# A change to a kernel

A Trainium2 kernel in raw Bass. Each change is traced through the code before it is run; then its result is given, and at the end why.

## The inputs

From the reference program:

~~~python
kernel_name = 'mk_conv_preact_d2_conv_nhwc256_r2_291665'
_drawn_inputs = setup_inputs
def setup_inputs(seed: int=0):
    np.random.seed(seed)
    _w = jnp.asarray
    def _rec_inputs():
        import jax
        import jax.numpy as jnp
        _gk = jax.random.key(seed)
        x = 7.22e-05 + 1 * jax.random.normal(jax.random.fold_in(_gk, 1), (32, 32, 32, 128), jnp.float32)
        return x
    x = _rec_inputs()
    def _L0_conv_setup():
        import jax, jax.numpy as jnp
        import numpy as np
        B, V, H, CIN, S = (32, 32, 32, 128, 128)
        key = jax.random.key(seed)
        k1, k2 = jax.random.split(key)
        x = jax.random.normal(k1, (B, V, H, CIN), dtype=jnp.float32)
        accumulators = jax.random.uniform(k2, (V, H, CIN, S), dtype=jnp.float32, minval=0.1, maxval=1.1)
        return {'x': x, 'accumulators': accumulators}
    _L0_conv_all = _L0_conv_setup()
    _L0_conv_in = {k: v for k, v in _L0_conv_all.items() if k in ('accumulators',)}
    del _L0_conv_all
    def _L1_conv_setup():
        import jax, jax.numpy as jnp
        import numpy as np
        NEG_SLOPE = 0.01
        LN_EPS = 1e-05
        L2_EPS = 1e-12
        key = jax.random.key(seed)
        ks = jax.random.split(key, 8)
        B, T, N, C = (16, 32, 32, 128)
        local_feat = jax.random.normal(ks[0], (B, T, N, C), dtype=jnp.float32)
        global_feat = jax.random.normal(ks[1], (B, C), dtype=jnp.float32)
        pos = jax.random.normal(ks[2], (B, T * N, 3), dtype=jnp.float32)
        adj_w = jax.random.normal(ks[3], (C, C), dtype=jnp.float32) * (1.0 / np.sqrt(C))
        affine_w = jax.random.normal(ks[4], (C, C), dtype=jnp.float32) * np.sqrt(2.0 / C)
        affine_b = jnp.zeros((C,), dtype=jnp.float32)
        ln_g = jnp.ones((C,), dtype=jnp.float32)
        ln_b = jnp.zeros((C,), dtype=jnp.float32)
        return {'local_feat': local_feat, 'global_feat': global_feat, 'pos': pos, 'adj_w': adj_w, 'affine_w': affine_w, 'affine_b': affine_b, 'ln_g': ln_g, 'ln_b': ln_b}
    _L1_conv_all = _L1_conv_setup()
    _L1_conv_in = {k: v for k, v in _L1_conv_all.items() if k in ('global_feat', 'pos', 'adj_w', 'affine_w', 'affine_b', 'ln_g', 'ln_b')}
    del _L1_conv_all
    return {'x': x, 'L0_conv_accumulators': _L0_conv_in['accumulators'], 'L1_conv_global_feat': _L1_conv_in['global_feat'], 'L1_conv_pos': _L1_conv_in['pos'], 'L1_conv_adj_w': _L1_conv_in['adj_w'], 'L1_conv_affine_w': _L1_conv_in['affine_w'], 'L1_conv_affine_b': _L1_conv_in['affine_b'], 'L1_conv_ln_g': _L1_conv_in['ln_g'], 'L1_conv_ln_b': _L1_conv_in['ln_b']}
def setup_inputs(seed=0):
    import zlib
    import numpy as np
    out = dict(_drawn_inputs(seed))
    spreads = {'L1_conv_affine_b': (0.0, 0.1), 'L1_conv_ln_g': (1.0, 0.2), 'L1_conv_ln_b': (0.0, 0.1)}
    factors = {}
    for name, (base, spread) in spreads.items():
        noise = np.random.default_rng([zlib.crc32(name.encode()), seed]).standard_normal(out[name].shape)
        drawn = base * np.exp(spread * noise) if base else spread * noise
        out[name] = jnp.asarray(drawn.astype(out[name].dtype))
    for name, factor in factors.items():
        out[name] = (out[name] * factor).astype(out[name].dtype)
    return out
~~~

## The kernel

This version passes the check below. Parts that the changes do not touch are left out, as marked.

~~~python
from contextlib import ExitStack
import concourse.bass as bass
import numpy as np
from concourse import mybir
F32 = mybir.dt.float32
F32R = mybir.dt.float32r
I32 = mybir.dt.int32
ALU = mybir.AluOpType
ACT = mybir.ActivationFunctionType
AX = mybir.AxisListType
P = 128
B = 32
NPOS = 1024
C = 128
G = 32
GC = C // G
GN_EPS, LN_EPS, NORM_MIN, SLOPE, SHARP = 1e-5, 1e-5, 1e-12, 0.01, 5.0
# ... lines 18 to 29 left out
NS = 12
TT = NPOS // P
HW = NPOS // 2
HT = TT // 2
# ... lines 34 to 39 stand in the diff
def casts_before(g):
    return (g // UN) * len(CAST) + sum(k < g % UN for k in CAST)
def build(nc, x, acc, adj_w, aff_w, aff_b, ln_g, ln_b, out):
    ctx = ExitStack()
    with ctx:
        def sem(name):
            return ctx.enter_context(nc.semaphore(name))
        def sb(name, shape, dt=F32, c=ctx):
            return c.enter_context(nc.sbuf_tensor(name, shape, dt))
        X = sb("X", [P, B, NPOS])
        ident = sb("ident", [P, P])
        Ac = sb("Ac", [P, C])
        b1 = sb("b1", [P, C])
        Bm = sb("Bm", [P, C])
        Dm = sb("Dm", [P, 32])
        ones = sb("ones", [P, 32])
# ... lines 56 to 61 stand in the diff
        l0 = ExitStack()
        Wt = sb("Wt", [P, WS, CP, C], c=l0)
        LL = sb("LL", [P, 2, 2, CJ * C], c=l0)
# ... lines 65 to 72 left out
        squares = sb("squares", [P, C], c=tmp)
# ... lines 74 to 84 left out
        tmp.close()
# ... lines 86 to 103 stand in the diff
        qy = sb("qy", [P, QH], c=l1)
        qa = sb("qa", [P, QH], c=l1)
# ... lines 106 to 111 stand in the diff
        SETUP = PS[:, 7, :]
        SL = [PS[:, i, :] for i in range(RING)]
        OO = [PS[:, i, :] for i in (4, 5)]
        W0, W1 = PS[:, 6, :], PS[:, 7, :]
        params_loaded = sem("params_loaded")
        consts_made = sem("consts_made")
        setup_steps = sem("setup_steps")
# ... lines 119 to 125 left out
        stat_steps = sem("stat_steps")
# ... lines 127 to 130 left out
        logs_ready = sem("logs_ready")
# ... lines 132 to 137 stand in the diff
        n2_clamped = sem("n2_clamped")
# ... lines 139 to 141 left out
        nT_ready = sem("nT_ready")
        nTh_ready = sem("nTh_ready")
        nTl_ready = sem("nTl_ready")
        queries_made = sem("queries_made")
# ... lines 146 to 152 stand in the diff
        weights_ready = sem("weights_ready")
        weights_cast = sem("weights_cast")
# ... lines 155 to 167 stand in the diff
        stored = sem("stored")
        g_pe = sem("g_pe")
        g_act = sem("g_act")
        g_dve = sem("g_dve")
# ... lines 172 to 174 left out
        def half(e):
# ... lines 176 to 181 stand in the diff
        GD_PREP, GA_PREP, GP_PREP = 18, 3, 5
        GD_FIN, GA_FIN, GP_FIN = 9, 2, 2
        GD = GD_PREP + TT * GD_TILE + 2 * GD_FIN
        GA = GA_PREP + TT * GA_TILE + 2 * GA_FIN
# ... lines 186 to 188 left out
        def _(sp):
# ... lines 190 to 197 left out
            for ch in range(NCH):
                if ch >= WS:
# ... lines 200 to 227 stand in the diff
                    sp.wait_ge(g_dve, b * GD + 5)
                    for q in range(Q):
                        sp.dma_start(SQ[:, q * QR:(q + 1) * QR], broadcast(n2y[32 * q:32 * q + 1, :])).then_inc(g_dma, 16)
# ... lines 231 to 247 left out
        def _(pool):
# ... lines 249 to 272 left out
            def difference(c):
                pool.wait_ge(logs_ready, c + 1)
                pool.tensor_tensor(LL[:, c % 2, 0, :], LL[:, c % 2, 0, :], LL[:, c % 2, 1, :], ALU.subtract)\
                    .then_inc(diff_ready, 1)
# ... lines 277 to 311 stand in the diff
                attention()
            with pool.Else():
                pool.wait_ge(stat_steps, 2 * NS)
        @block.scalar
        def _(act):
# ... lines 317 to 324 left out
            def exps(g, images):
                for b in images:
                    act.activation(ET[:, g % 2, b, :], X[:, b, g * GP:(g + 1) * GP], ACT.Exp,
                                   bias=NB[:, b:b + 1], scale=RS[:, b:b + 1]).then_inc(exps_ready, 1)
# ... lines 329 to 338 left out
            for c in range(NCH):
# ... lines 340 to 343 left out
                    exps(g + 1, range(i * per, (i + 1) * per))
# ... lines 345 to 354 stand in the diff
                act.activation(n2a[:, :], n2x[:, :], ACT.Ln).then_inc(n2_roots, 1)
                act.wait_ge(n2_roots, 2 * b + 1)
                if b:
                    act.wait_ge(rn_loaded, 64 * b)
# ... lines 359 to 376 stand in the diff
                sl = SL[g % RING]
                act.wait_ge(logits_ready, g + 1)
                if k not in CAST:
                    if g >= RING:
                        act.wait_ge(attended, g - RING + 1)
                    act.activation(Ph[:, g % RING, :], sl, ACT.Exp, scale=SHARP)
                act.activation(sl, sl, ACT.Exp, scale=SHARP).then_inc(weights_ready, 1)
# ... lines 384 to 440 stand in the diff
                        act.wait_ge(g_pe, p + (at + 1))
                        act.activation(qa[:, :], W1[:, 0:QH], ACT.Ln).then_inc(g_act, 1)
                        act.wait_ge(g_act, a + (GA_PREP + TT * GA_TILE + e * GA_FIN + 1))
                        act.activation(qy[:, :], qa[:, :], ACT.Exp, scale=-0.5).then_inc(g_act, 1)
# ... lines 445 to 451 left out
        def _(dve):
# ... lines 453 to 462 left out
            dve.tensor_copy(Ac[:, :], SETUP[:, 0:C]).then_inc(setup_steps, 1)
            dve.tensor_copy(b1[:, :], SETUP[:, C:2 * C]).then_inc(setup_steps, 1)
# ... lines 465 to 470 stand in the diff
            def piece(turn, m, b):
                w = NPOS // PIECES[turn]
                return dve.bn_stats(st[:, b, m, :], X[:, b, m * w:(m + 1) * w])
# ... lines 474 to 531 left out
                done = piece(1, PIECES[1] - 1, b)
# ... lines 533 to 547 stand in the diff
                                         op1=ALU.mult).then_inc(n2_steps, 1)
# ... lines 549 to 551 left out
                dve.scalar_tensor_tensor(out=n2y[:, :], in0=n2a[:, :], scalar=1.5, in1=n2y[:, :], op0=ALU.add,
                                         op1=ALU.mult).then_inc(n2_steps, 1)
            def queries_lower(b, e):
# ... lines 555 to 568 stand in the diff
                dve.wait_ge(weights_ready, g + 1)
                if g >= RING:
                    dve.wait_ge(attended, g - RING + 1)
# ... lines 572 to 574 left out
                dve.tensor_tensor(Pl[:, r, :], SL[r], Ph[:, r, :].bitcast(F32), ALU.subtract)\
# ... lines 576 to 647 stand in the diff
                    dve.wait_ge(g_act, a + 3)
                    dve.scalar_tensor_tensor(out=n2a[:, :], in0=n2x[:, :], scalar=-0.5, in1=n2y[:, :], op0=ALU.mult,
# ... lines 650 to 652 left out
                    step(4)
# ... lines 654 to 664 stand in the diff
                        dve.tensor_copy(uTh[:, e, :], w).then_inc(g_dve, 1)
                        step(9 + 2 * e)
                        dve.tensor_tensor(uTl[:, e, :], w, uTh[:, e, :].bitcast(F32), ALU.subtract).then_inc(g_dve, 1)
# ... lines 668 to 677 left out
                    for t in range(TT):
                        at, pt = GD_PREP + t * GD_TILE, GP_PREP + t * GP_TILE
                        dve.wait_ge(g_pe, p + (pt + 1))
                        dve.reduce_max(gmx[:, :], PS[:, 0:2, :].rearrange("p a c -> p (a c)"), AX.X).then_inc(g_dve, 1)
# ... lines 682 to 688 stand in the diff
                        if e:
                            dve.wait_ge(g_dma, b * GM + 16 * (2 * Q + 1))
                        dve.tensor_copy(Op[:, :], OO[e]).then_inc(g_dve, 1)
# ... lines 692 to 707 left out
                        dve.scalar_tensor_tensor(out=F[:, :], in0=F[:, :], scalar=SLOPE, in1=F[:, :], op0=ALU.mult,
                                                 op1=ALU.max).then_inc(g_dve, 1)
# ... lines 710 to 720 stand in the diff
                general()
        @block.tensor
        def _(pe):
# ... lines 724 to 758 left out
            def transposes(c):
# ... lines 760 to 763 left out
                for j in range(CJ):
                    last = pe.transpose(TR[u][:, j * C:(j + 1) * C], LL[:, u, 0, j * C:(j + 1) * C], ident[:, :])
# ... lines 766 to 774 left out
            def three(out_, lh, ll, rh, rl, start=True, stop=True):
# ... lines 776 to 789 stand in the diff
                for t in range(HT):
                    last = pe.matmul(w[:, t * C:(t + 1) * C], z[:, (e * HT + t) * C:(e * HT + t + 1) * C], Ac[:, :],
                                     start=True, stop=True)
                return last
# ... lines 794 to 819 stand in the diff
                if m == 0:
                    pe.wait_ge(uTl_ready, 2 * b + e + 1)
# ... lines 822 to 825 left out
                three(SL[g % RING], nTh[:, b % 2, t], nTl[:, b % 2, t], uTh[:, u, :], uTl[:, u, :])\
                    .then_inc(logits_ready, 1)
            def attend(g):
# ... lines 829 to 890 stand in the diff
# ... lines 891 to 894 left out
                        for i in (0, 1):
                            last = three(SL[i], uTh[:, e, n], uTl[:, e, n], nTh[:, 0, half(i)], nTl[:, 0, half(i)])
                        last.then_inc(g_pe, 1)
                        pe.wait_ge(g_act, a + (GA_PREP + t + 1))
                        if t:
# ... lines 900 to 911 stand in the diff
                        last.then_inc(g_pe, 1)
# ... lines 913 to 919 stand in the diff
# ... lines 920 to 945 left out
~~~

## The check

Each version is built for the chip and then run in the instruction-level simulator with its race detector on. The run must end, and the outputs must be finite and agree with the reference within bounds. A version can fail by a data race, a semaphore race, a deadlock, NaN or inf, wrong values, a read of memory that it has not written, or a refusal by the build. The simulator fills memory that was never written with NaN and refuses most reads of bytes that still belong to an earlier tile.

## Change 1, to the kernel above

~~~diff
--- before.py
+++ after.py
@@ -34,6 +34,9 @@
 UN = 2 * TT
 RING = 4
 LAG = 4
+PAIRS = 3
+AWAY = 5
+BACK = 9
 CAST = (3, 7, 11, 14)
 QR = NPOS // Q
 QH = HW // Q
@@ -56,6 +59,7 @@
         Whi = sb("Whi", [P, C], F32R)
         Wlo = sb("Wlo", [P, C], F32R)
         lbc = sb("lbc", [P, 1])
+        lb01 = sb("lb01", [P, 1])
         RS = sb("RS", [P, B])
         NB = sb("NB", [P, B])
         flag = sb("flag", [1, 1], I32)
@@ -86,18 +90,17 @@
         ET = sb("ET", [P, 2, B, GP], c=l0)
         l0.close()
         l1 = ExitStack()
-        ZB = sb("ZB", [P, 2, NPOS], c=l1)
+        ZB = sb("ZB", [P, NPOS], c=l1)
         SQ = sb("SQ", [P, NPOS], c=l1)
         nTh = sb("nTh", [P, 2, NPOS], F32R, l1)
         nTl = sb("nTl", [P, 2, NPOS], F32R, l1)
         uTh = sb("uTh", [P, 3, HW], F32R, l1)
         uTl = sb("uTl", [P, 3, HW], F32R, l1)
-        hh = sb("hh", [P, 3, HT, C], F32R, l1)
-        hl = sb("hl", [P, 3, HT, C], F32R, l1)
+        hh = sb("hh", [P, 4, HT, C], F32R, l1)
+        hl = sb("hl", [P, 4, HT, C], F32R, l1)
         Ph = sb("Ph", [P, RING, HW], F32R, l1)
         Pl = sb("Pl", [P, RING, HW], F32R, l1)
-        Op = sb("Op", [P, HW], c=l1)
-        F = sb("F", [P, HW], c=l1)
+        OpF = sb("OpF", [P, 2, HW], c=l1)
         n2x = sb("n2x", [P, QR], c=l1)
         n2y = sb("n2y", [P, QR], c=l1)
         n2a = sb("n2a", [P, QR], c=l1)
@@ -106,6 +109,13 @@
         gmx = sb("gmx", [P, 1], c=l1)
         gnm = sb("gnm", [P, 1], c=l1)
         l1.close()
+        room = [X[:, B - AWAY + i, :] for i in range(AWAY)]
+        ZT = [ZB[:, :], room[0]]
+        pairs = [OpF[:, :, :]] + [r.rearrange("p (t c) -> p t c", t=2) for r in room[1:PAIRS]]
+        hf = room[3].rearrange("p (e c) -> p e c", e=2)
+        qys = [qy[:, :], room[4][:, 0:QH]]
+        Op, F = OpF[:, 0, :], OpF[:, 1, :]
+        GT = OpF[:, :, :].rearrange("p t c -> p (t c)")
         PS = ctx.enter_context(nc.psum_tensor("PS", [P, 8, 512], F32))
         TR = [PS[:, i, :] for i in (4, 5)]
         MISC = PS[:, 6, :]
@@ -132,6 +142,8 @@
         diff_ready = sem("diff_ready")
         transposed = sem("transposed")
         x_added = sem("x_added")
+        spilled = [sem(f"spilled{i}") for i in range(AWAY)]
+        returned = sem("returned")
         z_ready = sem("z_ready")
         sq_ready = sem("sq_ready")
         n2_made = sem("n2_made")
@@ -146,7 +158,7 @@
         uTh_ready = sem("uTh_ready")
         uTl_ready = sem("uTl_ready")
         values_made = sem("values_made")
-        biased = sem("biased")
+        hf_ready = sem("hf_ready")
         hh_ready = sem("hh_ready")
         hl_ready = sem("hl_ready")
         logits_ready = sem("logits_ready")
@@ -155,13 +167,12 @@
         weights_split = sem("weights_split")
         attended = sem("attended")
         output_taken = sem("output_taken")
-        osq_ready = sem("osq_ready")
         q_made = sem("q_made")
         q_roots = sem("q_roots")
         q_steps = sem("q_steps")
-        rq_loaded = sem("rq_loaded")
+        rq_loaded = [sem(f"rq_loaded{e}") for e in (0, 1)]
+        output_scaled = sem("output_scaled")
         y_made = sem("y_made")
-        y_scaled = sem("y_scaled")
         y_shifted = sem("y_shifted")
         leaky_done = sem("leaky_done")
         residual_added = sem("residual_added")
@@ -176,6 +187,14 @@
             return slice(e * HW, (e + 1) * HW)
         def uslot(b, e):
             return e * (1 + b % 2)
+        def hslot(b, e):
+            return 2 * (b % 2) + e
+        def place(b):
+            return b if b < B - AWAY else b - (B - AWAY)
+        def out_of(n):
+            return pairs[n % PAIRS][:, 0, :]
+        def fac_of(n):
+            return pairs[n % PAIRS][:, 1, :]
         def broadcast(row):
             return row.unsqueeze(1).broadcast_to([1, P, row.shape[-1]])
         GD_TILE, GA_TILE, GP_TILE = 3, 1, 3
@@ -200,28 +219,43 @@
                     sp.wait_ge(products_ready, ch - WS + 1)
                 sp.dma_start(Wt[:, ch % WS, :, :], acc[ch, :, :].rearrange("k (i s) -> k i s", s=C))\
                     .then_inc(weights_loaded[ch % WS], 16)
+            def spill(i):
+                sp.dma_start(out[B - AWAY + i, :, :], room[i]).then_inc(spilled[i], 16)
             def load_rn(b):
                 sp.wait_ge(n2_steps, 3 * (b + 1))
+                if b:
+                    sp.wait_ge(nTl_ready, b)
                 for q in range(Q):
                     sp.dma_start(SQ[:, q * QR:(q + 1) * QR], broadcast(n2y[32 * q:32 * q + 1, :])).then_inc(rn_loaded, 16)
             def load_rq(b, e):
-                sp.wait_ge(q_steps, 3 * (2 * b + e + 1))
+                n = 2 * b + e
+                sp.wait_ge(q_steps, 3 * (n + 1))
                 for q in range(Q):
-                    sp.dma_start(F[:, q * QH:(q + 1) * QH], broadcast(qy[32 * q:32 * q + 1, :])).then_inc(rq_loaded, 16)
+                    sp.dma_start(fac_of(n)[:, q * QH:(q + 1) * QH],
+                                 broadcast(qys[e][32 * q:32 * q + 1, :])).then_inc(rq_loaded[e], 16)
             def store(b, e):
                 sp.wait_ge(residual_added, 2 * b + e + 1)
-                sp.dma_start(out[b, :, half(e)], X[:, b, half(e)]).then_inc(stored, 16)
+                sp.dma_start(out[b, :, half(e)], X[:, place(b), half(e)]).then_inc(stored, 16)
+            def bring_back(i):
+                sp.dma_start(X[:, i, :], out[B - AWAY + i, :, :]).then_inc(returned, 16)
             def attention():
-                for b in range(-2, B + 1):
-                    if b >= 1:
-                        store(b - 1, 0)
+                sp.wait_ge(stat_steps, 2 * NS)
+                for i in range(AWAY):
+                    spill(i)
+                for b in range(-2, B + 2):
+                    if b >= 2:
+                        store(b - 2, 0)
+                        store(b - 2, 1)
+                    if b == BACK:
+                        sp.wait_ge(stored, 16 * 2 * (BACK - 1))
+                        for i in range(AWAY):
+                            sp.wait_ge(spilled[i], 16)
+                            bring_back(i)
+                    if 1 <= b <= B:
+                        load_rq(b - 1, 0)
                         load_rq(b - 1, 1)
                     if b + 2 < B:
                         load_rn(b + 2)
-                    if b >= 1:
-                        store(b - 1, 1)
-                    if 0 <= b < B:
-                        load_rq(b, 0)
                 sp.wait_ge(stored, 16 * 2 * B)
             def general():
                 with sp.Fori(0, B) as b:
@@ -277,35 +311,43 @@
             for c in range(NCH):
                 difference(c)
             def unit_tokens(b):
-                if b:
-                    pool.wait_ge(values_made, 2 * b)
                 pool.wait_ge(z_ready, b + 1)
                 pool.wait_ge(rn_loaded, 64 * (b + 1))
-                pool.tensor_tensor(ZB[:, (b - 1) % 2, :], ZB[:, b % 2, :], SQ[:, :], ALU.mult).then_inc(nT_ready, 1)
+                pool.tensor_tensor(SQ[:, :], ZT[b % 2], SQ[:, :], ALU.mult).then_inc(nT_ready, 1)
             def tokens_lower(b):
                 pool.wait_ge(nTh_ready, b + 1)
-                pool.tensor_tensor(nTl[:, b % 2, :], ZB[:, (b - 1) % 2, :], nTh[:, b % 2, :].bitcast(F32),
+                pool.tensor_tensor(nTl[:, b % 2, :], SQ[:, :], nTh[:, b % 2, :].bitcast(F32),
                                    ALU.subtract).then_inc(nTl_ready, 1)
-            def output_squares(b, e):
-                pool.wait_ge(output_taken, 2 * b + e + 1)
-                if 2 * b + e:
-                    pool.wait_ge(residual_added, 2 * b + e)
-                pool.tensor_tensor(F[:, :], Op[:, :], Op[:, :], ALU.mult).then_inc(osq_ready, 1)
+            def values_lower(b, e):
+                pool.wait_ge(hh_ready, 2 * b + e + 1)
+                s = hslot(b, e)
+                pool.tensor_tensor(hl[:, s, :, :].rearrange("p t c -> p (t c)"), hf[:, e, :],
+                                   hh[:, s, :, :].rearrange("p t c -> p (t c)").bitcast(F32), ALU.subtract)\
+                    .then_inc(hl_ready, 1)
+            def scale_output(b, e):
+                n = 2 * b + e
+                pool.wait_ge(rq_loaded[e], 64 * (b + 1))
+                pool.tensor_tensor(fac_of(n), out_of(n), fac_of(n), ALU.mult).then_inc(output_scaled, 1)
             def add_residual(b, e):
-                pool.wait_ge(leaky_done, 2 * b + e + 1)
-                xv = X[:, b, half(e)]
-                pool.tensor_tensor(xv, xv, F[:, :], ALU.add).then_inc(residual_added, 1)
+                n = 2 * b + e
+                pool.wait_ge(leaky_done, n + 1)
+                xv = X[:, place(b), half(e)]
+                pool.tensor_tensor(xv, xv, out_of(n), ALU.add).then_inc(residual_added, 1)
             def attention():
-                for b in range(-1, B + 1):
+                for b in range(-1, B + 2):
+                    if b >= 2:
+                        add_residual(b - 2, 0)
                     if b + 1 < B:
                         unit_tokens(b + 1)
+                    if b >= 2:
+                        add_residual(b - 2, 1)
+                    if b + 1 < B:
+                        values_lower(b + 1, 0)
                         tokens_lower(b + 1)
-                    if b >= 1:
-                        add_residual(b - 1, 0)
-                        output_squares(b - 1, 1)
-                        add_residual(b - 1, 1)
-                    if 0 <= b < B:
-                        output_squares(b, 0)
+                        values_lower(b + 1, 1)
+                    if 1 <= b <= B:
+                        scale_output(b - 1, 0)
+                        scale_output(b - 1, 1)
             pool.wait_ge(flag_ready, 1)
             bounded = pool.value_load(flag[0:1, 0:1], min_val=0, max_val=1)
             with pool.If(bounded == 1):
@@ -345,10 +387,16 @@
                 logs(c)
             roots(1)
             def token_squares(b):
-                act.wait_ge(stat_steps, 2 * NS)
-                if b:
-                    act.wait_ge(nT_ready, b)
-                act.activation(SQ[:, :], X[:, b, :], ACT.Square, bias=NB[:, b:b + 1], scale=RS[:, b:b + 1])\
+                if b < 2:
+                    act.wait_ge(stat_steps, 2 * NS)
+                    if b:
+                        act.wait_ge(spilled[0], 16)
+                else:
+                    act.wait_ge(nT_ready, b - 1)
+                    act.wait_ge(values_made, 2 * (b - 1))
+                if b == B - AWAY:
+                    act.wait_ge(returned, 16 * AWAY)
+                act.activation(ZT[b % 2], X[:, place(b), :], ACT.Square, bias=NB[:, b:b + 1], scale=RS[:, b:b + 1])\
                     .then_inc(sq_ready, 1)
             def norm_roots(b):
                 act.wait_ge(n2_clamped, b + 1)
@@ -359,18 +407,17 @@
                 act.activation(n2y[:, :], n2a[:, :], ACT.Exp, scale=-0.5).then_inc(n2_roots, 1)
             def tokens_upper(b):
                 act.wait_ge(nT_ready, b + 1)
-                act.activation(nTh[:, b % 2, :], ZB[:, (b - 1) % 2, :], ACT.Copy).then_inc(nTh_ready, 1)
+                act.activation(nTh[:, b % 2, :], SQ[:, :], ACT.Copy).then_inc(nTh_ready, 1)
             def queries_upper(b, e):
-                n = 2 * b + e + 1
-                act.wait_ge(queries_made, n)
+                act.wait_ge(queries_made, 2 * b + e + 1)
                 if b and e == 0:
                     act.wait_ge(logits_ready, UN * (b - 1) + TT)
                 act.activation(uTh[:, uslot(b, e), :], W0, ACT.Copy).then_inc(uTh_ready, 1)
             def values_upper(b, e):
-                act.wait_ge(biased, 2 * b + e + 1)
-                if b and e == 0:
-                    act.wait_ge(attended, UN * (b - 1) + TT + HT)
-                act.activation(hh[:, uslot(b, e), :, :], W0.rearrange("p (t c) -> p t c", c=C), ACT.Copy)\
+                act.wait_ge(hf_ready, 2 * b + e + 1)
+                if b >= 2:
+                    act.wait_ge(attended, UN * (b - 2) + TT + HT * (e + 1))
+                act.activation(hh[:, hslot(b, e), :, :].rearrange("p t c -> p (t c)"), hf[:, e, :], ACT.Copy)\
                     .then_inc(hh_ready, 1)
             def weights(b, k):
                 g = UN * b + k
@@ -384,57 +431,71 @@
             def take_output(b, e):
                 n = 2 * b + e
                 act.wait_ge(attended, UN * b + (e + 1) * TT)
-                if n:
-                    act.wait_ge(y_made, n)
-                act.activation(Op[:, :], OO[e], ACT.Copy).then_inc(output_taken, 1)
+                if n >= PAIRS:
+                    act.wait_ge(residual_added, n - PAIRS + 1)
+                elif n:
+                    act.wait_ge(spilled[n], 16)
+                act.activation(out_of(n), OO[e], ACT.Copy).then_inc(output_taken, 1)
+                act.activation(fac_of(n), OO[e], ACT.Square).then_inc(output_taken, 1)
             def deviation_roots(b, e):
                 n = 2 * b + e
                 act.wait_ge(q_made, n + 1)
-                act.activation(qa[:, :], W1[:, 0:QH], ACT.Ln).then_inc(q_roots, 1)
+                act.activation(qa[:, :], (W0, W1)[e][:, 0:QH], ACT.Ln).then_inc(q_roots, 1)
                 act.wait_ge(q_roots, 2 * n + 1)
-                if n:
-                    act.wait_ge(rq_loaded, 64 * n)
-                act.activation(qy[:, :], qa[:, :], ACT.Exp, scale=-0.5).then_inc(q_roots, 1)
+                if b:
+                    act.wait_ge(rq_loaded[e], 64 * b)
+                elif e:
+                    act.wait_ge(spilled[4], 16)
+                act.activation(qys[e], qa[:, :], ACT.Exp, scale=-0.5).then_inc(q_roots, 1)
+            def shift_rows(b, e):
+                n = 2 * b + e
+                act.wait_ge(y_made, n + 1)
+                act.activation(out_of(n), (W1, W0)[e], ACT.Identity, bias=lb01[:, :], scale=SLOPE).then_inc(y_shifted, 1)
             def attention():
-                for b in range(-2, B + 1):
+                for b in range(-2, B + 2):
                     for k in range(UN):
                         if 0 <= b < B:
                             weights(b, k)
-                        if k == 1 and 0 <= b < B:
-                            values_upper(b, 1)
-                        if k == 4 and b >= 1:
-                            take_output(b - 1, 1)
-                        if k == 4 and 0 <= b + 1 < B:
-                            tokens_upper(b + 1)
-                        if k == 5 and b + 2 < B:
-                            token_squares(b + 2)
-                        if k == 7 and b >= 1:
+                        if k == 0 and b >= 2:
+                            shift_rows(b - 2, 1)
+                        if k == 1 and 0 <= b + 1 < B:
+                            values_upper(b + 1, 0)
+                        if k == 3:
+                            if 1 <= b <= B:
+                                take_output(b - 1, 1)
+                                deviation_roots(b - 1, 0)
+                            if 0 <= b + 1 < B:
+                                tokens_upper(b + 1)
+                        if k == 4:
+                            if 0 <= b + 1 < B:
+                                values_upper(b + 1, 1)
+                            if b + 2 < B:
+                                token_squares(b + 2)
+                        if k == 7 and b + 2 < B:
+                            norm_roots(b + 2)
+                        if k == 7 and 1 <= b <= B:
                             deviation_roots(b - 1, 1)
-                        if k == 8 and b + 2 < B:
-                            norm_roots(b + 2)
                         if k == 9 and 0 <= b + 1 < B:
                             queries_upper(b + 1, 0)
-                        if k == 11 and 0 <= b + 1 < B:
+                        if k == 12 and 0 <= b + 1 < B:
                             queries_upper(b + 1, 1)
                         if k == 12 and 0 <= b < B:
                             take_output(b, 0)
-                        if k == 15 and 0 <= b < B:
-                            deviation_roots(b, 0)
-                        if k == 15 and 0 <= b + 1 < B:
-                            values_upper(b + 1, 0)
+                        if k == 13 and 1 <= b <= B:
+                            shift_rows(b - 1, 0)
             def general():
                 act.wait_ge(stat_steps, 2 * NS)
                 with act.Fori(0, B) as b:
                     d, p, a = b * GD, b * GPE, b * GA
                     act.wait_ge(g_dve, d + 1)
-                    act.activation(SQ[:, :], ZB[:, 0, :], ACT.Square).then_inc(g_act, 1)
+                    act.activation(SQ[:, :], ZB[:, :], ACT.Square).then_inc(g_act, 1)
                     act.wait_ge(g_dve, d + 2)
                     act.activation(n2a[:, :], n2x[:, :], ACT.Ln).then_inc(g_act, 1)
                     act.wait_ge(g_act, a + 2)
                     act.activation(n2y[:, :], n2a[:, :], ACT.Exp, scale=-0.5).then_inc(g_act, 1)
                     for t in range(TT):
                         act.wait_ge(g_dve, d + (GD_PREP + t * GD_TILE + 2))
-                        act.activation(ZB[:, 0, :], PS[:, 0:2, :].rearrange("p a c -> p (a c)"), ACT.Exp,
+                        act.activation(ZB[:, :], PS[:, 0:2, :].rearrange("p a c -> p (a c)"), ACT.Exp,
                                        bias=gnm[:, :], scale=SHARP).then_inc(g_act, 1)
                     for e in (0, 1):
                         at = GP_PREP + TT * GP_TILE + e * GP_FIN
@@ -465,6 +526,7 @@
             dve.wait_ge(setup_steps, 8)
             dve.memset(Ac[:, C - 1:C], 0.0).then_inc(setup_steps, 1)
             dve.memset(b1[:, C - 1:C], 1.0).then_inc(setup_steps, 1)
+            dve.tensor_scalar(lb01[:, :], lbc[:, :], SLOPE, None, ALU.mult).then_inc(setup_steps, 1)
             dve.wait_ge(bound_summed, 1)
             dve.tensor_scalar(flag[0:1, 0:1], SETUP[0:1, 3 * C:3 * C + 1], SHARP**4, LIMIT**4, ALU.mult, ALU.is_le)\
                 .then_inc(flag_ready, 1)
@@ -533,15 +595,12 @@
             done.then_inc(stat_pieces, 1)
             statistics(1)
             def tokens(b):
-                if b:
-                    dve.wait_ge(nTl_ready, b)
-                else:
-                    dve.wait_ge(stat_steps, 2 * NS)
-                dve.tensor_scalar(ZB[:, b % 2, :], X[:, b, :], RS[:, b:b + 1], NB[:, b:b + 1], ALU.mult, ALU.add)\
+                dve.wait_ge(n2_made, b + 1)
+                dve.tensor_scalar(ZT[b % 2], X[:, place(b), :], RS[:, b:b + 1], NB[:, b:b + 1], ALU.mult, ALU.add)\
                     .then_inc(z_ready, 1)
             def clamp(b):
                 dve.wait_ge(n2_made, b + 1)
-                dve.tensor_scalar(n2x[:, :], W1[:, 0:QR], NORM_MIN**2, None, ALU.max).then_inc(n2_clamped, 1)
+                dve.tensor_scalar(n2x[:, :], W0[:, 0:QR], NORM_MIN**2, None, ALU.max).then_inc(n2_clamped, 1)
             def inverse_norms(b):
                 dve.wait_ge(n2_roots, 2 * b + 2)
                 dve.scalar_tensor_tensor(out=n2a[:, :], in0=n2x[:, :], scalar=-0.5, in1=n2y[:, :], op0=ALU.mult,
@@ -555,14 +614,14 @@
                 dve.wait_ge(uTh_ready, 2 * b + e + 1)
                 dve.tensor_tensor(uTl[:, uslot(b, e), :], W0, uTh[:, uslot(b, e), :].bitcast(F32), ALU.subtract)\
                     .then_inc(uTl_ready, 1)
-            def values_bias(b, e):
+            def values_full(b, e):
                 dve.wait_ge(values_made, 2 * b + e + 1)
-                v = W0.rearrange("p (t c) -> p t c", c=C)
-                dve.tensor_tensor(v, v, b1[:, :].unsqueeze(1).broadcast_to([P, HT, C]), ALU.add).then_inc(biased, 1)
-            def values_lower(b, e):
-                dve.wait_ge(hh_ready, 2 * b + e + 1)
-                dve.tensor_tensor(hl[:, uslot(b, e), :, :], W0.rearrange("p (t c) -> p t c", c=C),
-                                  hh[:, uslot(b, e), :, :].bitcast(F32), ALU.subtract).then_inc(hl_ready, 1)
+                if b:
+                    dve.wait_ge(hl_ready, 2 * (b - 1) + e + 1)
+                elif e == 0:
+                    dve.wait_ge(spilled[3], 16)
+                dve.tensor_tensor(hf[:, e, :].rearrange("p (t c) -> p t c", c=C), W1.rearrange("p (t c) -> p t c", c=C),
+                                  b1[:, :].unsqueeze(1).broadcast_to([P, HT, C]), ALU.add).then_inc(hf_ready, 1)
             def weights(b, k):
                 g = UN * b + k
                 r = g % RING
@@ -576,72 +635,53 @@
                     .then_inc(weights_split, 1)
             def inverse_deviations(b, e):
                 n = 2 * b + e
+                y = qys[e]
                 dve.wait_ge(q_roots, 2 * n + 2)
-                dve.scalar_tensor_tensor(out=qa[:, :], in0=W1[:, 0:QH], scalar=-0.5, in1=qy[:, :], op0=ALU.mult,
+                dve.scalar_tensor_tensor(out=qa[:, :], in0=(W0, W1)[e][:, 0:QH], scalar=-0.5, in1=y, op0=ALU.mult,
                                          op1=ALU.mult).then_inc(q_steps, 1)
                 dve.wait_ge(q_steps, 3 * n + 1)
-                dve.tensor_tensor(qa[:, :], qa[:, :], qy[:, :], ALU.mult).then_inc(q_steps, 1)
+                dve.tensor_tensor(qa[:, :], qa[:, :], y, ALU.mult).then_inc(q_steps, 1)
                 dve.wait_ge(q_steps, 3 * n + 2)
-                dve.scalar_tensor_tensor(out=qy[:, :], in0=qa[:, :], scalar=1.5, in1=qy[:, :], op0=ALU.add,
+                dve.scalar_tensor_tensor(out=y, in0=qa[:, :], scalar=1.5, in1=y, op0=ALU.add,
                                          op1=ALU.mult).then_inc(q_steps, 1)
-            def scale_rows(b, e):
-                n = 2 * b + e
-                dve.wait_ge(y_made, n + 1)
-                dve.wait_ge(rq_loaded, 64 * (n + 1))
-                dve.tensor_tensor(F[:, :], W1, F[:, :], ALU.mult).then_inc(y_scaled, 1)
-            def shift_rows(b, e):
-                n = 2 * b + e
-                dve.wait_ge(y_scaled, n + 1)
-                dve.tensor_scalar(F[:, :], F[:, :], lbc[:, :], None, ALU.add).then_inc(y_shifted, 1)
             def leaky(b, e):
                 n = 2 * b + e
                 dve.wait_ge(y_shifted, n + 1)
-                dve.scalar_tensor_tensor(out=F[:, :], in0=F[:, :], scalar=SLOPE, in1=F[:, :], op0=ALU.mult,
+                dve.scalar_tensor_tensor(out=out_of(n), in0=(W1, W0)[e], scalar=lbc[:, :], in1=out_of(n), op0=ALU.add,
                                          op1=ALU.max).then_inc(leaky_done, 1)
             def attention():
-                for b in range(-2, B + 1):
+                for b in range(-2, B + 2):
                     for k in range(UN):
                         if 0 <= b < B:
                             weights(b, k)
-                        if k == 0 and 0 <= b < B:
-                            values_lower(b, 0)
-                        if k == 1 and 0 <= b < B:
-                            values_bias(b, 1)
-                        if k == 2 and 0 <= b < B:
-                            values_lower(b, 1)
-                        if k == 3 and b >= 1:
-                            scale_rows(b - 1, 0)
-                            shift_rows(b - 1, 0)
-                        if k == 4 and b >= 1:
-                            leaky(b - 1, 0)
-                        if k == 7 and b >= 1:
+                        if k == 0 and 0 <= b + 1 < B:
+                            values_full(b + 1, 0)
+                        if k == 0 and b >= 2:
+                            leaky(b - 2, 1)
+                        if k == 3 and 0 <= b + 1 < B:
+                            values_full(b + 1, 1)
+                        if k == 4 and 1 <= b <= B:
+                            inverse_deviations(b - 1, 0)
+                        if k == 6 and b + 2 < B:
+                            clamp(b + 2)
+                            tokens(b + 2)
+                        if k == 7 and 1 <= b <= B:
                             inverse_deviations(b - 1, 1)
-                        if k == 7 and b + 2 < B:
-                            if b > -2:
-                                tokens(b + 2)
-                            clamp(b + 2)
                         if k == 8 and b + 2 < B:
                             inverse_norms(b + 2)
                         if k == 9 and 0 <= b + 1 < B:
                             queries_lower(b + 1, 0)
-                        if k == 11 and 0 <= b + 1 < B:
+                        if k == 12 and 0 <= b + 1 < B:
                             queries_lower(b + 1, 1)
-                        if k == 11 and b >= 1:
-                            scale_rows(b - 1, 1)
-                            shift_rows(b - 1, 1)
-                        if k == 12 and b >= 1:
-                            leaky(b - 1, 1)
-                        if k == 14 and 0 <= b + 1 < B:
-                            values_bias(b + 1, 0)
-                        if k == 15 and 0 <= b < B:
-                            inverse_deviations(b, 0)
+                        if k == 13 and 1 <= b <= B:
+                            leaky(b - 1, 0)
             def general():
                 with dve.Fori(0, B) as b:
                     d, p, a = b * GD, b * GPE, b * GA
                     xb = X[:, bass.ds(b, 1), :].rearrange("c o n -> c (o n)")
                     def step(i):
                         dve.wait_ge(g_dve, d + i)
-                    dve.tensor_scalar(ZB[:, 0, :], xb, RS[:, bass.ds(b, 1)], NB[:, bass.ds(b, 1)], ALU.mult, ALU.add)\
+                    dve.tensor_scalar(ZB[:, :], xb, RS[:, bass.ds(b, 1)], NB[:, bass.ds(b, 1)], ALU.mult, ALU.add)\
                         .then_inc(g_dve, 1)
                     dve.wait_ge(g_pe, p + 1)
                     dve.tensor_scalar(n2x[:, :], W1[:, 0:QR], NORM_MIN**2, None, ALU.max).then_inc(g_dve, 1)
@@ -654,11 +694,11 @@
                     dve.scalar_tensor_tensor(out=n2y[:, :], in0=n2a[:, :], scalar=1.5, in1=n2y[:, :], op0=ALU.add,
                                              op1=ALU.mult).then_inc(g_dve, 1)
                     dve.wait_ge(g_dma, b * GM + 16 * Q)
-                    dve.tensor_tensor(ZB[:, 1, :], ZB[:, 0, :], SQ[:, :], ALU.mult).then_inc(g_dve, 1)
+                    dve.tensor_tensor(GT, ZB[:, :], SQ[:, :], ALU.mult).then_inc(g_dve, 1)
                     step(6)
-                    dve.tensor_copy(nTh[:, 0, :], ZB[:, 1, :]).then_inc(g_dve, 1)
+                    dve.tensor_copy(nTh[:, 0, :], GT).then_inc(g_dve, 1)
                     step(7)
-                    dve.tensor_tensor(nTl[:, 0, :], ZB[:, 1, :], nTh[:, 0, :].bitcast(F32), ALU.subtract)\
+                    dve.tensor_tensor(nTl[:, 0, :], GT, nTh[:, 0, :].bitcast(F32), ALU.subtract)\
                         .then_inc(g_dve, 1)
                     dve.wait_ge(g_pe, p + 3)
                     for e, w in ((0, W0), (1, W1)):
@@ -682,7 +722,7 @@
                         step(at + 1)
                         dve.tensor_scalar(gnm[:, :], gmx[:, :], -SHARP, None, ALU.mult).then_inc(g_dve, 1)
                         dve.wait_ge(g_pe, p + (pt + 2))
-                        dve.tensor_copy(ZB[:, 1, :], PS[:, 2:4, :].rearrange("p a c -> p (a c)")).then_inc(g_dve, 1)
+                        dve.tensor_copy(GT, PS[:, 2:4, :].rearrange("p a c -> p (a c)")).then_inc(g_dve, 1)
                     for e in (0, 1):
                         at, pt = GD_PREP + TT * GD_TILE + e * GD_FIN, GP_PREP + TT * GP_TILE + e * GP_FIN
                         dve.wait_ge(g_pe, p + (GP_PREP + TT * GP_TILE + e * GP_FIN))
@@ -710,11 +750,9 @@
                         step(at + 8)
                         xv = X[:, bass.ds(b, 1), half(e)].rearrange("c o n -> c (o n)")
                         dve.tensor_tensor(xv, xv, F[:, :], ALU.add).then_inc(g_dve, 1)
-            tokens_first = 0
             dve.wait_ge(flag_ready, 1)
             bounded = dve.value_load(flag[0:1, 0:1], min_val=0, max_val=1)
             with dve.If(bounded == 1):
-                tokens(tokens_first)
                 attention()
             with dve.Else():
                 dve.wait_ge(stat_steps, 2 * NS)
@@ -776,14 +814,14 @@
                 pe.matmul(out_, lh, rh, start=start, stop=False)
                 pe.matmul(out_, lh, rl, start=False, stop=False)
                 return pe.matmul(out_, ll, rh, start=False, stop=stop)
-            def norms_into(w):
+            def norms_into(w, squares):
                 for q in range(Q):
-                    last = pe.matmul(w[32 * q:32 * q + 32, 0:QR], ones[:, :], SQ[:, q * QR:(q + 1) * QR],
+                    last = pe.matmul(w[32 * q:32 * q + 32, 0:QR], ones[:, :], squares[:, q * QR:(q + 1) * QR],
                                      start=True, stop=True)
                 return last
-            def deviations_into(w):
+            def deviations_into(w, squares):
                 for q in range(Q):
-                    last = pe.matmul(w[32 * q:32 * q + 32, 0:QH], Dm[:, :], F[:, q * QH:(q + 1) * QH],
+                    last = pe.matmul(w[32 * q:32 * q + 32, 0:QH], Dm[:, :], squares[:, q * QH:(q + 1) * QH],
                                      start=True, stop=True)
                 return last
             def values_into(w, z, e):
@@ -794,26 +832,33 @@
             def norms(b):
                 pe.wait_ge(sq_ready, b + 1)
                 if b >= 3:
-                    pe.wait_ge(q_steps, 3 * (2 * (b - 3) + 1) + 1)
-                elif b:
-                    pe.wait_ge(n2_clamped, b)
-                norms_into(W1).then_inc(n2_made, 1)
+                    pe.wait_ge(q_steps, 3 * (2 * (b - 3)) + 1)
+                elif b == 2:
+                    pe.wait_ge(uTl_ready, 2)
+                elif b == 1:
+                    pe.wait_ge(n2_clamped, 1)
+                norms_into(W0, ZT[b % 2]).then_inc(n2_made, 1)
             def queries(b, e):
                 if e:
                     pe.wait_ge(uTl_ready, 2 * b + 1)
                 else:
                     pe.wait_ge(nTl_ready, b + 1)
-                    if b:
-                        pe.wait_ge(hl_ready, 2 * b)
+                    if b + 1 < B:
+                        pe.wait_ge(n2_clamped, b + 2)
+                    else:
+                        pe.wait_ge(q_steps, 3 * (2 * (b - 2)) + 1)
                 h = half(e)
                 three(W0, Whi[:, :], Wlo[:, :], nTh[:, b % 2, h], nTl[:, b % 2, h]).then_inc(queries_made, 1)
             def values(b, e):
                 if e:
-                    pe.wait_ge(hl_ready, 2 * b + 1)
+                    pe.wait_ge(hf_ready, 2 * b + 1)
                 else:
                     pe.wait_ge(z_ready, b + 1)
-                    pe.wait_ge(uTl_ready, 2 * b + 2)
-                values_into(W0, ZB[:, b % 2, :], e).then_inc(values_made, 1)
+                    if b >= 3:
+                        pe.wait_ge(leaky_done, 2 * (b - 3) + 1)
+                    elif b:
+                        pe.wait_ge(hf_ready, 2 * b)
+                values_into(W1, ZT[b % 2], e).then_inc(values_made, 1)
             def logits(b, k):
                 e, m = divmod(k, TT)
                 g = UN * b + k
@@ -829,62 +874,71 @@
                 b, k = divmod(g, UN)
                 e, m = divmod(k, TT)
                 if m == 0 and b:
-                    pe.wait_ge(output_taken, 2 * b + e - 1)
+                    pe.wait_ge(output_taken, 2 * (2 * (b - 1) + e + 1))
                 if k % HT == 0 and k < TT:
                     pe.wait_ge(hl_ready, 2 * b + k // HT + 1)
                 pe.wait_ge(weights_split, g + 1)
-                s, t = uslot(b, m // HT), m % HT
+                s, t = hslot(b, m // HT), m % HT
                 three(OO[e], hh[:, s, t, :], hl[:, s, t, :], Ph[:, g % RING, :], Pl[:, g % RING, :],
                       start=m == 0, stop=m == TT - 1).then_inc(attended, 1)
             def deviations(b, e):
                 n = 2 * b + e
-                pe.wait_ge(osq_ready, n + 1)
-                if n:
-                    pe.wait_ge(y_scaled, n)
-                deviations_into(W1).then_inc(q_made, 1)
+                pe.wait_ge(output_taken, 2 * (n + 1))
+                if e:
+                    if b + 2 < B:
+                        pe.wait_ge(hf_ready, 2 * (b + 2) + 2)
+                    else:
+                        pe.wait_ge(leaky_done, n - 2)
+                elif b:
+                    pe.wait_ge(leaky_done, n)
+                else:
+                    pe.wait_ge(uTl_ready, 2 * (b + 1) + 2)
+                deviations_into((W0, W1)[e], fac_of(n)).then_inc(q_made, 1)
             def rows(b, e):
                 n = 2 * b + e
-                pe.wait_ge(q_steps, 3 * n + 1)
-                if e and b + 3 < B:
-                    pe.wait_ge(n2_clamped, b + 4)
-                pe.matmul(W1, Bm[:, :], Op[:, :], start=True, stop=True).then_inc(y_made, 1)
+                pe.wait_ge(output_scaled, n + 1)
+                if e == 0:
+                    pe.wait_ge(q_steps, 3 * (n + 1) + 1)
+                elif b + 2 < B:
+                    pe.wait_ge(uTl_ready, 2 * (b + 2) + 2)
+                pe.matmul((W1, W0)[e], Bm[:, :], fac_of(n), start=True, stop=True).then_inc(y_made, 1)
             def attention():
-                for b in range(-2, B + 1):
+                for b in range(-2, B + 2):
                     for k in range(UN):
                         g = UN * b + k - LAG
                         if 0 <= g < UN * B:
                             attend(g)
                         if 0 <= b < B:
                             logits(b, k)
-                        if k == 1 and 0 <= b < B:
-                            values(b, 1)
-                        if k == 2 and b >= 1:
+                        if k == 0 and 0 <= b + 1 < B:
+                            values(b + 1, 0)
+                        if k == 0 and b >= 2:
+                            rows(b - 2, 1)
+                        if k == 3 and 0 <= b + 1 < B:
+                            values(b + 1, 1)
+                        if k == 3 and 1 <= b <= B:
+                            deviations(b - 1, 0)
+                        if k == 6 and b + 2 < B:
+                            norms(b + 2)
+                        if k == 7 and 1 <= b <= B:
+                            deviations(b - 1, 1)
+                        if k == 9 and 0 <= b + 1 < B:
+                            queries(b + 1, 0)
+                        if k == 12 and 0 <= b + 1 < B:
+                            queries(b + 1, 1)
+                        if k == 13 and 1 <= b <= B:
                             rows(b - 1, 0)
-                        if k == 6 and b >= 1:
-                            deviations(b - 1, 1)
-                        if k == 7 and b + 2 < B:
-                            norms(b + 2)
-                        if k == 8 and 0 <= b + 1 < B:
-                            queries(b + 1, 0)
-                        if k == 10 and 0 <= b + 1 < B:
-                            queries(b + 1, 1)
-                        if k == 10 and b >= 1:
-                            rows(b - 1, 1)
-                        if k == 13 and 0 <= b + 1 < B:
-                            values(b + 1, 0)
-                        if k == 14 and 0 <= b < B:
-                            deviations(b, 0)
             def general():
                 with pe.Fori(0, B) as b:
                     d, a = b * GD, b * GA
                     pe.wait_ge(g_act, a + 1)
-                    norms_into(W1).then_inc(g_pe, 1)
+                    norms_into(W1, SQ[:, :]).then_inc(g_pe, 1)
                     pe.wait_ge(g_dve, d + 8)
                     for e, w in ((0, W0), (1, W1)):
                         three(w, Whi[:, :], Wlo[:, :], nTh[:, 0, half(e)], nTl[:, 0, half(e)]).then_inc(g_pe, 1)
                     pe.wait_ge(g_dve, d + 12)
                     for e, w in ((0, W0), (1, W1)):
-                        values_into(w, ZB[:, 0, :], e).then_inc(g_pe, 1)
+                        values_into(w, ZB[:, :], e).then_inc(g_pe, 1)
                     pe.wait_ge(g_dve, d + GD_PREP)
                     for t in range(TT):
                         e, q = divmod(t, HT)
@@ -900,12 +954,12 @@
                             pe.wait_ge(g_dve, d + at)
                         for m in range(TT):
                             last = pe.transpose(SL[2 + m // HT][:, m % HT * P:(m % HT + 1) * P],
-                                                ZB[:, 0, m * P:(m + 1) * P], ident[:, :])
+                                                ZB[:, m * P:(m + 1) * P], ident[:, :])
                         last.then_inc(g_pe, 1)
                         pe.wait_ge(g_dve, d + (at + 3))
                         o = OO[e][:, n]
                         for m in range(TT):
-                            pt = ZB[:, 1, m * P:(m + 1) * P]
+                            pt = GT[:, m * P:(m + 1) * P]
                             s, r = divmod(m, HT)
                             pe.matmul(o, hh[:, s, r, :].bitcast(F32), pt, start=m == 0, stop=False)
                             last = pe.matmul(o, hl[:, s, r, :].bitcast(F32), pt, start=False, stop=m == TT - 1)
@@ -913,7 +967,7 @@
                     for e in (0, 1):
                         at = GD_PREP + TT * GD_TILE + e * GD_FIN
                         pe.wait_ge(g_dve, d + (at + 2))
-                        deviations_into(W1).then_inc(g_pe, 1)
+                        deviations_into(W1, F).then_inc(g_pe, 1)
                         pe.wait_ge(g_dve, d + (at + 5))
                         pe.matmul(W0, Bm[:, :], Op[:, :], start=True, stop=True).then_inc(g_pe, 1)
                     pe.wait_ge(g_dve, d + GD)
~~~

### Trace

1. The hunks, in the diff's order.
- Constants PAIRS=3, AWAY=5, BACK=9; new `lb01` [P,1].
- `ZB` loses 4 KiB, `hh`/`hl` gain 2 KiB each, `Op`+`F` become `OpF`. `room` = X images 27..31, giving `ZT[1]`, two pairs, `hf`, `qys[1]`.
- Semaphores: `spilled[5]`, `returned`, `hf_ready`, `rq_loaded[2]`, `output_scaled` added; `biased`, `osq_ready`, `y_scaled` removed.
- SP: spill, bring_back, and new load and store order.
- Pool: in-place `SQ`, `values_lower`, `scale_output`, residual.
- ACT: squares into `ZT`, `take_output` makes a copy and a square, `shift_rows`, new slots.
- DVE: `lb01`, `tokens` after norms, `values_full`, `inverse_deviations` per half, one-op `leaky`, new slots.
- PE: bank 6 (W0) and bank 7 (W1) reassigned, with new waits.
- General branch: `ZB[:, 1]` becomes `GT`.

2. Space. Per partition: ZB −4096 B, hh +2048, hl +2048, OpF 4096 in place of 2048+2048. Net zero in l1. `lb01` adds 4 B outside, before any padding. The full total needs left-out allocations, so no sum can be formed; growth is tiny.

3. Spill and return. Is X[27..31] safe as scratch? `spill(i)` follows `stat_steps` 2*NS. First writers wait: squares(1) on `spilled[0]`, take_output n=1,2 on `spilled[1]`,`[2]`, values_full(0,0) on `spilled[3]`, the Exp for n=1 on `spilled[4]`. `values_full(0,1)` follows (0,0) on DVE. At b=9 SP waits `stored` 256; images 0..7 have given 16 stores × 16 = 256, all that were issued, so intermediate counts cannot mislead. Images return to places 0..4. `token_squares(27)` waits `returned` 80, the full total; tokens(27) follows through `sq_ready` and `n2_made`. Closed.

4. Bank 6 in iteration i: rows(i-2,1), deviations(i-1,0), norms(i+2), queries(i+1,0), queries(i+1,1).
- rows(b,1) waits `uTl_ready` 2(b+2)+2, the last query split. For b=30, `output_scaled` 62 follows pool's wait on `rq_loaded[0]`, which follows q_steps of n=60.
- deviations(b,0) waits `leaky_done` 2b, which is leaky(b-1,1); b=0 waits `uTl_ready` 4.
- norms(b) waits q_steps 6(b-3)+1, the only W0 read of `inverse_deviations(b-3,0)`; b=2 waits `uTl_ready` 2, b=1 waits `n2_clamped` 1.
- queries(b,0) waits `n2_clamped` b+2; b=31 waits q_steps 175 = 3*58+1, which is n=58, deviations(29,0). These cover ACT readers too, since the DVE reader waits on ACT.

5. Bank 7: values(i+1,0), values(i+1,1), deviations(i-1,1), rows(i-1,0). values(b,0) waits `leaky_done` 2(b-3)+1, or `hf_ready` 2b early. deviations(b,1) waits `hf_ready` 2(b+2)+2, and at the tail `leaky_done` n-2: for n=61 that is 59, leaky(29,0). rows(b,0) waits 3(n+1)+1, the W1 read for n+1. Closed.

6. OO banks and pairs. attend(b,e) waits `output_taken` 2*(2(b-1)+e+1), both ACT reads. Pair n%3 is reused after `residual_added` n-2. fac goes square, PE read, DMA (after q_steps 3(n+1), hence after `q_made`), pool product, rows read. `leaky` gives max(W+lb, 0.01*W+0.01*lb), since `lb01` is SLOPE times `lbc`; scaling columns before Bm is equal to scaling them after. Closed.

7. SQ and hh. `load_rn(b)` waits `nTl_ready` b, and that follows both reads of the in-place SQ. `hslot` has four slots; `values_upper(b,e)` waits `attended` 16(b-2)+8+4(e+1), the last attend on that slot's half of image b-2. `hf` is rewritten after `hl_ready` of the previous image and half. Squares(b) overwrite ZT[b%2] after `nT_ready` b-1 and `values_made` 2(b-1), both readers of image b-2. Closed.

8. Deadlock. In iteration b, SP's store(b-2,1) needs leaky(b-2,1), which needs rows(b-2,1) at k=0, whose `output_scaled` comes from pool iteration b-1 and loads of SP iteration b-1. unit_tokens(b+1) needs load_rn(b+1), also SP iteration b-1. take_output(b,1) in iteration b+1 needs `residual_added` 2b, minus one: (b-1,0), first in that pool iteration. No cycle among printed waits.

9. `qy` was split per half into `qys`, but `qa` is still one buffer. Writers and readers: ACT `act.activation(qa[:, :], (W0, W1)[e][:, 0:QH], ACT.Ln)`, the ACT Exp reading it, and three DVE ops in `inverse_deviations`. What holds ACT's Ln for (b,1) until DVE has finished with `qa` for (b,0)? Its only direct wait is `q_made` n+1. Formerly deviations(n) waited `y_scaled` n, which followed `rq_loaded` and so all q_steps; that wait is gone.

10. Middle trip, iteration 10 (b=9). ACT at k=7 first runs norm_roots(12), waiting `n2_clamped` 13. That clamp is on DVE at k=6, after inverse_deviations(9,0) at k=4; the Trainium skill gives VectorE a strict FIFO queue. This orders the reuse while `b + 2 < B` holds in the loop, that is through iteration 29.

11. Last trip that runs `deviation_roots`, iteration 32, where `norm_roots` is skipped and no weights run.
- ACT at k=3: take_output(31,1) brings `output_taken` to 128; then deviation_roots(31,0), Ln and Exp for n=62, `q_roots` 126.
- DVE at k=4 waits `q_roots` 126, then writes `qa`, rewrites it and reads it, q_steps 187..189.
- PE: deviations(31,0), then deviations(31,1), waiting `output_taken` 128 (already met) and `leaky_done` 61, which is leaky(30,0) of iteration 31. Neither depends on q_steps of n=62. `q_made` reaches 64.
- ACT at k=7 waits `q_made` 64 and writes `qa` by Ln. `rq_loaded[1]` is waited only after the Ln and counts image 30.
So ACT's write to `qa` and DVE's three accesses for n=62 start from the same point with nothing between them.

12. Iteration 30 (b=29) is the first trip without norm_roots. deviations(29,1) waits `hf_ready` 64, values_full(31,1) at DVE k=3, before the inverse at k=4. attend(30,3), just before logits(30,7), needs the split of k=3 only. Lines 822 to 825 are left out and could matter here, but iteration 32 issues no logits, so they cannot close step 11.

13. The general branch: `GT` holds the tokens until nTh and nTl are made, then probabilities, before Op and F are written. No fault met there. `lb01` adds one `setup_steps` count after the two memsets; the later setup waits are left out.

14. Ranking. Banks, pairs, spills and counts close. The shared `qa` does not: the tail iterations lack the clamp that indirectly ordered it, and iteration 32 leaves the pair unordered on every schedule of the bounded branch. ACT can write immediately after its Exp, while DVE is still iterating, so values could be damaged too, but the race detector meets the unordered accesses first. The forecast is a data race on `qa` between ScalarE's Ln for (31,1), or already (29,1), and VectorE's `inverse_deviations`.

Verdict before the run: it fails with a data race (chance of passing: 8 in 100).

### Result

The version failed with a data race.

~~~text
RaceCondition: Single-core race (core 0)
WRITE(qa) without proper synchronization with prior op READ(qa) which is DVE instruction #1417, but this WRITE is only synchronized with DVE instructions through #1413.
Prior Instruction I-8566 : DVE TensorScalarPtr wait:S[q_steps]>=176 out=[dt.float32@qy_set:[[128, 128], [1, 128]]] in=[dt.float32@qa_set:[[128, 128], [1, 128]], 1.5, dt.float32@qy_set:[[128, 128], [1, 128]]] op0=AluOpType.add reverse0=False op1=AluOpType.mult reverse1=False apply_transpose=False is_tensor_scalar_addr=False is_scalar_tensor_tensor=True is_tensor_tensor_scan=False negate_second_output=False  update:S[q_steps]++1
Current Instruction I-5135 : ACT Activation wait:S[q_made]>=60 out=[dt.float32@qa_set:[[128, 128], [1, 128]]] in=[dt.float32@PS_set+3584:[[4096, 128], [1, 128]], 0, 1, 0] func=ActivationFunctionType.Ln  update:S[q_roots]++1
~~~

## Trying a fix

Steps 9 and 12 found it: the refused write, waiting `q_made` 60, is Ln for n=59, (29,1); the unsynchronized DVE read of `qa`, waiting `q_steps` 176, is the last step for n=58, (29,0). The Ln must wait for `q_steps` 3*n, which covers every trip.

~~~diff
--- before.py
+++ after.py
@@ -441,4 +441,6 @@
                 n = 2 * b + e
                 act.wait_ge(q_made, n + 1)
+                if n:
+                    act.wait_ge(q_steps, 3 * n)
                 act.activation(qa[:, :], (W0, W1)[e][:, 0:QH], ACT.Ln).then_inc(q_roots, 1)
                 act.wait_ge(q_roots, 2 * n + 1)
~~~

The count 3*n is reached only when all three DVE steps of half n-1 have finished, so the next Ln follows their reads and writes of `qa`. No cycle is added: those steps stand at k=4 or k=7, and their ACT inputs precede the new wait in program order. Later increments need this half's `q_roots`. The banks and pairs of iterations 30 to 33 also close on recount. Left-out lines, and tail iterations not yet run, remain the risk. Chance of passing: 88 in 100.

The patched version passed the check.

The run confirms in the simulator that ordering each Ln after the previous half's three `q_steps` removes the race and causes no deadlock; the patched version was not run on a chip. It cures the fault and keeps the whole change. It gives up only the freedom of the next Ln to overlap the previous half's DVE steps, which one `qa` cannot allow. A `qa` per half would be another place to mend, untried.

## Why change 1 failed

The deciding rule, from the message, is that a write must be synchronised with the prior read. The Trainium skill's architecture overview calls unsynchronised concurrent access to the same memory a real hazard, so a chip could compute a half's inverse from overwritten `qa`; not run. Before the change the chain through `y_scaled` and `rq_loaded` protected `qa` on every trip, as step 9 says.

The trace in hindsight. The forecast was right. Step 9 decided it by asking what holds the Ln until DVE has finished with the shared `qa`, and steps 10 to 12 found where the indirect order ends.

Step 12 had already reached the pair that the message names, (29,0) against (29,1), but held back because lines 822 to 825 are left out; the result settles that doubt, since nothing there ordered the pair. Step 11's numbers recount correctly, but the failing run stopped before that pair. The patched version covers it with `q_steps` 189. Its passing run supports the closures of steps 3 to 8 for the bounded branch, in the simulator only.

To carry over. When a change splits one scratch buffer per half but leaves its partner shared, and drops the wait chain that serialised the halves, trace the partner's reuse in the last trips, where a guard such as `b + 2 < B` removes the work that ordered it indirectly.
